# A change to a kernel

A Trainium2 kernel in raw Bass. Each change is traced through the code before it is run; then its result is given, and at the end why.

## The inputs

From the reference program:

~~~python
kernel_name = 'mk_hybrid_d1_jaxref_r8_59cd37'
~~~

The reference program's inputs, by name, type and shape:

~~~text
L0_attn_a_resid: float32 [16, 256, 128]
L0_attn_a_norm_w: float32 [128]
L0_attn_a_skip_w: float32 [256, 128]
L0_attn_a_in_w: float32 [256, 128]
L0_attn_a_conv_w: float32 [256, 1, 4]
L0_attn_a_conv_b: float32 [256]
L0_attn_a_wd1: float32 [64, 256]
L0_attn_a_wd2: float32 [256, 64]
L0_attn_a_wd2_b: float32 [256]
L0_attn_a_wb: float32 [16, 256]
L0_attn_a_wc: float32 [16, 256]
L0_attn_a_A_log: float32 [256, 16]
L0_attn_a_W_D: float32 [256]
L0_attn_a_out_w: float32 [128, 256]
L0_attn_b_W: float32 [400, 128]
L0_ffn_wqkv: float32 [2, 128, 1536]
L0_ffn_q_scale: float32 [2, 64]
L0_ffn_k_scale: float32 [2, 64]
L0_ffn_wo: float32 [2, 512, 128]
L0_ffn_ln_g: float32 [2, 128]
L0_ffn_ln_b: float32 [2, 128]
L0_ffn_w1: float32 [2, 128, 682]
L0_ffn_b1: float32 [2, 682]
L0_ffn_w2: float32 [2, 341, 128]
L0_ffn_b2: float32 [2, 128]
~~~

## The kernel

This version passes the check below. Parts that the changes do not touch are left out, as marked.

~~~python
from contextlib import ExitStack
import concourse.bass as bass
from concourse import mybir
P = 128
F32 = mybir.dt.float32
BF16 = mybir.dt.bfloat16
ALU = mybir.AluOpType
ACT = mybir.ActivationFunctionType
AX = mybir.AxisListType
NSEQ, L, D = 16, 256, 128
T = L // P
E, NS, DD, CONV = 256, 16, 64, 4
EC = E // P
GN = 2
NG = NS // GN
H, DH, W = 8, 64, 64
INNER = H * DH
HID = int(D * 4 * 2 / 3)
HC = (HID + P - 1) // P
HR = [min(P, HID - c * P) for c in range(HC)]
PH, PS = 16, 8
PG = PH // 4
LN_EPS = 1e-5
AHEAD = 2
LN_PARTS = 2
LN_PART = NSEQ // LN_PARTS
CALLS = 2
class Stream:
    def __init__(self, sem, steps):
        self.sem, self.steps = sem, steps
        self.index = {s: n for n, s in enumerate(steps)}
        assert len(self.index) == len(steps)
        self.at = 0
        self.credit = AHEAD * len(steps)
    def __call__(self, i, step):
        return (i + (AHEAD - 1)) * len(self.steps) + (self.index[step] + 1)
    def all(self, i):
        return (i + AHEAD) * len(self.steps)
    def done(self, step):
        assert self.steps[self.at % len(self.steps)] == step, (self.steps[self.at % len(self.steps)], step)
        self.at += 1
        return self.sem, 1
class Stages:
    def __init__(self, new_sem, name, order, stages):
        self.order = order.split()
        self.stage = {s: n for n, st in enumerate(stages) for s in st.split()}
        self.streams = [Stream(new_sem(f"{name}_{n}"), mine) if mine else None for n, mine in
                        enumerate([[s for s in self.order if self.stage[s] == n] for n in range(len(stages))])]
    def at(self, i, step):
        stream = self.streams[self.stage[step]]
        return stream.sem, stream(i, step)
    def done(self, step):
        return self.streams[self.stage[step]].done(step)
def run_windows(eng, stages, step, count):
    n = 1 + max(stages.stage.values())
    def window(k, parity, live):
        for s in stages.order:
            lag = stages.stage[s]
            if lag in live:
                step(s, k - lag, (parity - lag) % 2)
# ... lines 61 to 68 left out
F_STAGES = [
    "zc xT hT qk0 v0 sq0 ve0 v1 ve1 ss0 cl0 rn0 kn0 qa0 qb0 qs0 qk1 sq1 ss1 cl1 rn1 kn1 qa1 qb1 qs1 T00 "
    "Te00 T01 Te01 T10 Te10 T11 Te11",
    "s00 nm00 p00 pT000 pe000 o00 rs00 on00 s01 nm01 p01 pT010 pe010 o01 rs01 on01 s10 nm10 p10 pT100 "
    "pe100 pT101 pe101 o10 rs10 on10 s11 nm11 p11 pT110 pe110 pT111 pe111 o11 rs11 on11",
    "oT0 oe0 oT1 oe1 wo z1 sh hb st mv vv rv zb hn hnT he w1a g0 w1b g1 u1 w1c u0 w2 z2"]
F_ORDER = {
    "dve": "zc hT nm00 z1 ss0 cl0 nm01 rs00 st mv kn0 nm10 qa0 hn on00 ss1 cl1 nm11 pe101 rs01 on01 qs0 kn1 qa1 "
        "u1 rs10 on10 pe111 qs1 u0 rs11 on11 z2",
    "pe": "oT0 xT s00 oT1 qk0 wo pT000 v0 s01 sh o00 v1 s10 pT010 qk1 pT100 s11 pT101 hnT o01 w1a pT110 o10 w1b "
        "pT111 T00 w1c T01 o11 T10 w2 T11",
    "act": "oe0 oe1 p00 sq0 ve0 pe000 hb p01 pe010 p10 sq1 ve1 pe100 he p11 g0 pe110 g1 Te00 Te01 Te10 Te11",
    "pool": "rn0 vv rv qb0 rn1 qb1 zb"}
P_STAGES = [
    "zc xT xTe g abs min exp ln lg cum hg hi r1 mid mid2 lo hgT he v vc q0 qc0 q1 qc1 k0 kc0 k1 kc1",
    "bc00 e00 s00 ab00 u00 m00 rm00 p00 pT00 pe00 o00 bc01 e01 s01 ab01 u01 m01 rm01 p01 pT01 pe01 o01 "
    "bc02 e02 s02 ab02 u02 m02 rm02 p02 pT02 pe02 o02 bc03 e03 s03 ab03 u03 m03 rm03 p03 pT03 pe03 o03 "
    "bc10 e10 s10 ab10 u10 m10 rm10 p10 pT10 pe10 o10 bc11 e11 s11 ab11 u11 m11 rm11 p11 pT11 pe11 o11 "
    "bc12 e12 s12 ab12 u12 m12 rm12 p12 pT12 pe12 o12 bc13 e13 s13 ab13 u13 m13 rm13 p13 pT13 pe13 o13 "
    "ot0",
    "ot1 OT0 rn0 y0 OT1 rn1 y1 x"]
P_ORDER = {
    "dve": "ot1 zc u00 m00 rn0 rm00 y0 u01 m01 rn1 y1 u02 m02 rm01 pe00 min u03 rm02 pe01 m03 lg cum rm03 hg hi "
        "u10 pe02 m10 he rm10 u11 vc r1 pe03 m11 rm11 u12 m12 ot0 pe10 u13 rm12 pe11 m13 mid mid2 rm13 pe12 kc0 pe13 "
        "lo kc1",
    "pe": "bc00 s00 OT0 bc01 s01 OT1 bc02 s02 xT bc03 g s03 bc10 pT00 s10 o00 pT01 s11 o01 pT02 hgT bc11 s12 pT03 v "
        "bc12 s13 o02 o03 pT10 bc13 q0 pT11 o10 q1 pT12 o11 k0 pT13 o12 k1 o13",
    "act": "e00 ab00 e01 ab01 e02 xTe p00 ab02 abs e03 ab03 p01 exp ln ab10 p02 e10 ab11 p03 e11 ab12 e12 p10 "
        "ab13 p11 e13 qc0 p12 qc1 p13",
    "pool": "x"}
M_STAGES = [
    "sq me rr xr xT xTe xe xs skip gate u bc ue hi r1 mid2 mid lo z abs exp ln delta xx dx",
    "bB0 bC0 a0 c0 bx0 h0 hc0 y0 bB1 bC1 a1 c1 bx1 h1 hc1 y1 bB2 bC2 a2 c2 bx2 h2 hc2 y2 bB3 bC3 a3 c3 bx3 h3 hc3 y3 "
    "bB4 bC4 a4 c4 bx4 h4 hc4 y4 bB5 bC5 a5 c5 bx5 h5 hc5 y5 bB6 bC6 a6 c6 bx6 h6 hc6 y6 bB7 bC7 a7 c7 bx7 h7 hc7 y7",
    "ys yg out x"]
M_ORDER = {
    "dve": "ys bx0 xr h0 bx1 yg h1 bx2 x h2 bx3 h3 bx4 h4 bx5 ue h5 bx6 h6 r1 bx7 h7 lo delta",
    "pe": "bB0 bC0 bB1 xT bC1 bB2 xe bC2 bB3 out y0 skip bC3 bB4 u bc bC4 bB5 y1 bC5 bB6 y2 z y3 bC6 bB7 bC7 y4 y5 y6 y7",
    "act": "sq a0 c0 a1 c1 xTe a2 c2 a3 xs gate c3 a4 c4 hi a5 a6 c5 abs exp c6 mid2 mid a7 ln c7",
    "pool": "me rr hc0 hc1 hc2 hc3 hc4 hc5 hc6 xx hc7 dx"}
def run_layers(eng, stages, step, count):
    n = 1 + max(stages.stage.values())
    assert n == 3 and count % 2 == 0
    def window(k, parity, live, layer_of):
        for s in stages.order:
            lag = stages.stage[s]
            if lag in live:
                layer = layer_of(lag)
                step(s, layer, k - lag - layer * count, (parity - lag) % 2)
    for k in (1, 2):
        window(k, k % 2, range(k), lambda lag: 0)
    for layer in range(2):
        with eng.Fori(0, (count - 2) // 2) as p:
            for b in (1, 0):
                window(2 * p + (layer * count + 4 - b), b, range(n), lambda lag: layer)
        if layer == 0:
            for k in (count + 1, count + 2):
                window(k, k % 2, range(n), lambda lag: int(k - lag > count))
    for k in (2 * count + 1, 2 * count + 2):
        window(k, k % 2, range(k - 2 * count, n), lambda lag: 1)
def build(nc, ins, out):
    with ExitStack() as ctx:
        def sb(name, shape, dt=F32):
            return ctx.enter_context(nc.sbuf_tensor(name, shape, dt))
        m_ctx = ExitStack()
        def m_sb(name, shape, dt=F32):
            return m_ctx.enter_context(nc.sbuf_tensor(name, shape, dt))
        def sem(name):
            return ctx.enter_context(nc.semaphore(name))
        bank = [ctx.enter_context(nc.psum_tensor(f"bank{n}", [P, 512], F32)) for n in range(2)]
        pair = [ctx.enter_context(nc.psum_tensor(f"pair{n}", [P, 1024], F32)) for n in range(3)]
        X = sb("X", [P, NSEQ, L])
        Z = sb("Z", [P, NSEQ, L])
        ident = sb("ident", [P, P])
        identb = sb("identb", [P, P], BF16)
        sel = sb("sel", [96, 32, P], BF16)
# ... lines 145 to 160 left out
        stored = sem("stored")
        consts = [(ident[:], "ident"), (identb[:], "identb"), (sel[:], "sel"), (band[:], "band"), (tri[:], "tri"),
                  (shift[:], "shift"), (carry[:], "carry")]
        mw = dict(
# ... lines 165 to 169 left out
        m_A = sb("m_A", [P, EC, NS])
        m_a = sb("m_a", [P, 2, GN, EC, L])
        pe_m, act_m, dve_m, pool_m = (Stages(sem, "m_" + e, M_ORDER[e], M_STAGES) for e in ("pe", "act", "dve", "pool"))
        ln_stats, ln_z = sem("ln_stats"), sem("ln_z")
        ln_moments, ln_var, ln_centred, ln_rstd = (sem("ln_" + n) for n in ("moments", "var", "centred", "rstd"))
# ... lines 175 to 183 left out
        f_p = sb("f_p", [P, T, 4, L])
        pe_f, act_f, dve_f, pool_f = (Stages(sem, "f_" + e, F_ORDER[e], F_STAGES) for e in ("pe", "act", "dve", "pool"))
        f_first, f_last = ["wqkv", "qs"], ["wo", "w1", "w2", "b2", "lg", "lb", "b1"]
        assert sorted(fw) == sorted(f_first + f_last)
        f_first_loaded = sem("f_first_loaded")
        f_last_loaded = sem("f_last_loaded")
        f_table = sem("f_table")
        zeroed = sem("zeroed")
        x_done = sem("x_done")
        pw = dict(wqk=sb("p_wqk", [P, 2, PG, P]), wv=sb("p_wv", [P, D]), wg=sb("p_wg", [P, PH]))
        consts += [(t[:], "p_" + n) for n, t in pw.items()]
        p_v = sb("p_v", [P, 2, T, PH, 32])
        p_g3 = sb("p_g3", [96, 2, L], BF16)
        m_taps = m_sb("m_taps", [P, CONV, E])
        consts += [(m_taps[:], "m_taps")]
        m_inc = m_sb("m_inc", [P, CONV, E])
        m_xT = m_sb("m_xT", [P, CONV - 1 + L])
        m_sq = m_sb("m_sq", [P, T, P])
        m_ss = m_sb("m_ss", [P, T])
        m_rr = m_sb("m_rr", [P, T])
        m_xr = m_sb("m_xr", [P, T, P])
        m_xs = m_sb("m_xs", [P, 2, EC, L])
        m_gate = m_sb("m_gate", [P, 2, EC, L])
        m_u = m_sb("m_u", [DD + 1, L])
        m_r = m_sb("m_r", [96, L])
        m_mid = m_sb("m_mid", [96, L], BF16)
        m_bc = m_sb("m_bc", [96, 2, L], BF16)
        m_t = m_sb("m_t", [P, 3, EC, L])
        m_delta = m_sb("m_delta", [P, 2, EC, L])
        m_dx = m_sb("m_dx", [P, 2, EC, L])
        m_xx = m_sb("m_xx", [P, 2, L])
        m_h = m_sb("m_h", [P, 2, GN, EC, L])
        m_c = m_sb("m_c", [P, 2, GN, L])
        m_hc = m_sb("m_hc", [P, 2, GN, EC, L])
        m_y = m_sb("m_y", [P, EC, L])
        m_yg = m_sb("m_yg", [P, EC, L])
        m_ctx.close()
        f_zc = m_sb("f_zc", [P, L])
        f_z1 = m_sb("f_z1", [P, L])
        f_sq = m_sb("f_sq", [P, 2 * INNER])
        f_ss = m_sb("f_ss", [P, 2 * H])
        f_cs = m_sb("f_cs", [P, 2 * H])
        f_rn = m_sb("f_rn", [P, 2 * H])
        f_kn = m_sb("f_kn", [P, 2, 2 * H, DH])
        f_qa = m_sb("f_qa", [P, 2, 2 * H, DH])
        f_qb = m_sb("f_qb", [P, 2, 2 * H, DH])
        f_qT = m_sb("f_qT", [P, 2, H, L])
        f_kT = m_sb("f_kT", [P, 2, H // 2, L])
        f_nm = m_sb("f_nm", [P, 2, 4])
        f_pT = m_sb("f_pT", [P, 2, 8, P])
        f_rs = m_sb("f_rs", [P, 4])
        f_o = m_sb("f_o", [P, 2, T, H, DH])
        f_oT = m_sb("f_oT", [P, INNER // P, L])
        f_hb = m_sb("f_hb", [P, T, P])
        f_st = m_sb("f_st", [P, T, 6])
        f_mv = m_sb("f_mv", [P, T, 2])
        f_ve = m_sb("f_ve", [P, T])
        f_rv = m_sb("f_rv", [P, T])
        f_hn = m_sb("f_hn", [P, T, P])
        f_hnT = m_sb("f_hnT", [P, L])
        f_g = m_sb("f_g", [P, HC, L])
        f_u = m_sb("f_u", [P, HC, L])
        f_zb = m_sb("f_zb", [P, L])
        m_ctx.close()
        p_zc = sb("p_zc", [P, L])
        p_xT = sb("p_xT", [P, L])
        p_qT = sb("p_qT", [P, 2, PH, L])
# ... lines 251 to 259 left out
        p_rm = sb("p_rm", [P, 2, 4])
        p_p = sb("p_p", [P, 2, 4, L])
        p_pT = sb("p_pT", [P, 2, 8, P])
        p_oT = sb("p_oT", [P, T, PG, P])
        p_rn = sb("p_rn", [P, T, PH])
        p_y = sb("p_y", [P, T, PH, PS])
        pe_p, act_p, dve_p, pool_p = (Stages(sem, "p_" + e, P_ORDER[e], P_STAGES) for e in ("pe", "act", "dve", "pool"))
        def credit(eng, *streams):
            for s in streams:
                for t in s.streams if isinstance(s, Stages) else [s]:
                    if t:
                        eng.sem_inc(t.sem, t.credit)
        def half(t, k):
            return t[:, 512 * k:512 * k + 512]
        m_x_ps = half(pair[0], 0).rearrange("p (c l) -> p c l", c=EC)
        m_xT_ps = bank[0][:, 0:L]
        m_u_ps = bank[0][0:DD, 0:L]
        m_bc_ps = bank[0][64:96, L:2 * L]
        m_y_ps = bank[1][:].rearrange("p (c l) -> p c l", c=EC)
        m_bx_ps = pair[2][:].rearrange("p (n c l) -> p n c l", n=GN, c=EC)
        def m_bcast(g, k):
            return (half(pair[0], 1) if k else half(pair[1], g % 2)).rearrange("p (n l) -> p n l", n=GN)
        def seq(t, i):
            return t[:, i - 1, :]
        def tiles(ap):
            return ap.rearrange("p (t d) -> p t d", t=T)
        def m_before(stages, i, step, g, back):
            return stages.at(i if g >= back else i - 1, f"{step}{(g - back) % NG}")
        M_LAST = NG - 1
        def m_pe(pe, s, i, b):
            k, g = s.rstrip("0123456789"), int("0" + s[len(s.rstrip("0123456789")):])
            if s == "xT":
                pe.wait_ge(*dve_m.at(i, "xr"))
                pe.wait_ge(*dve_m.at(i - 1, "lo"))
                for t in range(T):
                    mm = nc.tensor.transpose(m_xT_ps[:, t * P:t * P + P], m_xr[:, t, :], ident[:])
            elif s == "xe":
                pe.wait_ge(*act_m.at(i, "xTe"))
                pe.wait_ge(const_set, 15)
                pe.wait_ge(*dve_m.at(i - 1, "delta"))
                for c in range(EC):
                    for j in range(CONV):
                        mm = nc.tensor.matmul(m_x_ps[:, c, :], m_inc[:, j, c * P:c * P + P], m_xT[:, j:j + L],
                                              start=j == 0, stop=j == CONV - 1)
            elif s == "skip":
                pe.wait_ge(*act_m.at(i, "xs"))
                for c in range(EC):
                    mm = nc.tensor.matmul(m_x_ps[:, c, :], mw["skip_w"][:, c * P:c * P + P], m_xT[:, CONV - 1:],
                                          start=True, stop=True)
            elif s == "u" or s == "bc":
                pe.wait_ge(*act_m.at(i, "xs"))
                o, w = (m_u_ps, mw["wd1"]) if s == "u" else (m_bc_ps, mw["wbc"])
                for c in range(EC):
                    mm = nc.tensor.matmul(o, w[:, c, :], m_xs[:, b, c, :], start=c == 0, stop=c == EC - 1)
            elif s == "z":
                pe.wait_ge(const_set, 16)
                pe.wait_ge(*dve_m.at(i, "ue"))
                pe.wait_ge(*act_m.at(i, "gate"))
                for c in range(EC):
                    mm = nc.tensor.matmul(m_x_ps[:, c, :], mw["wd2"][:, c * P:c * P + P], m_u[:], start=True, stop=True)
            elif k == "bB" or k == "bC":
                pe.wait_ge(*dve_m.at(i, "lo"))
                pe.wait_ge(*(m_before(dve_m, i, "bx", g, 2) if k == "bB" else m_before(act_m, i, "c", g, 1)))
                c = "BC".index(k[1])
                for n in range(GN):
                    mm = nc.tensor.matmul(m_bcast(g, c)[:, n, :], sel[:, c * NS + g * GN + n, :], m_bc[:, b, :],
                                          start=True, stop=True)
            elif k == "y":
                pe.wait_ge(*pool_m.at(i, f"hc{g}"))
                if g == 0:
                    pe.wait_ge(*dve_m.at(i - 1, "x"))
                for n in range(GN):
                    mm = nc.tensor.matmul(bank[1][:], ident[:], m_hc[:, g % 2, n].rearrange("p c l -> p (c l)"),
                                          start=g == 0 and n == 0, stop=g == NG - 1 and n == GN - 1)
            elif s == "out":
                pe.wait_ge(*dve_m.at(i, "yg"))
                for t in range(T):
                    for c in range(EC):
                        mm = nc.tensor.matmul(bank[1][:, t * P:t * P + P], m_yg[:, c, t * P:t * P + P],
                                              mw["out_w"][:, c, :], start=c == 0, stop=c == EC - 1)
            mm.then_inc(*pe_m.done(s))
        def m_act(act, s, i, b, z_at):
            k, g = s.rstrip("0123456789"), int("0" + s[len(s.rstrip("0123456789")):])
            if s == "sq":
                act.wait_ge(*pool_m.at(i - 1, "me"))
                for t in range(T):
                    op = nc.scalar.activation(m_sq[:, t, :], tiles(seq(Z, z_at))[:, t, :], ACT.Square,
                                              accum_out=m_ss[:, t:t + 1])
            elif s == "xTe":
                act.wait_ge(*pe_m.at(i, "xT"))
                act.wait_ge(*pe_m.at(i - 1, "skip"))
                op = nc.scalar.activation(m_xT[:, CONV - 1:], m_xT_ps, ACT.Copy, scale=mw["norm_w"][:])
            elif s == "gate":
                act.wait_ge(*pe_m.at(i, "skip"))
                act.wait_ge(*dve_m.at(i - 2, "yg"))
                op = nc.scalar.activation(m_gate[:, b], m_x_ps, ACT.Silu)
                nc.scalar.preload_act_table_set("natural_log_exp_and_others")
            elif s == "xs":
                act.wait_ge(*pe_m.at(i, "xe"))
                act.wait_ge(*dve_m.at(i - 2, "ys"))
                for c in range(EC):
                    op = nc.scalar.activation(m_xs[:, b, c, :], m_x_ps[:, c, :], ACT.Silu, bias=mw["conv_b"][:, c:c + 1])
            elif s == "hi":
                act.wait_ge(*pe_m.at(i, "bc"))
                act.wait_ge(*pe_m.at(i - 2, f"bB{M_LAST}"))
                act.wait_ge(*pe_m.at(i - 2, f"bC{M_LAST}"))
                op = nc.scalar.activation(m_bc[64:96, b], m_bc_ps, ACT.Copy)
            elif s == "mid2":
                act.wait_ge(*dve_m.at(i, "r1"))
                op = nc.scalar.activation(m_bc[32:64, b], m_r[64:96], ACT.Copy)
            elif s == "mid":
                act.wait_ge(*dve_m.at(i - 1, "lo"))
                op = nc.scalar.activation(m_mid[64:96], m_r[64:96], ACT.Copy)
            elif s == "abs":
                act.wait_ge(*pe_m.at(i, "z"))
                op = nc.scalar.activation(m_t[:, 0], m_x_ps, ACT.Abs)
            elif s == "exp":
                act.wait_ge(*act_m.at(i, "abs"))
                op = nc.scalar.activation(m_t[:, 1], m_t[:, 0], ACT.Exp, scale=-1.0)
            elif s == "ln":
                act.wait_ge(*act_m.at(i, "exp"))
                act.wait_ge(*dve_m.at(i - 1, "delta"))
                op = nc.scalar.activation(m_t[:, 2], m_t[:, 1], ACT.Ln, bias=ones[:, 0:1])
            elif k == "a":
                act.wait_ge(const_set, 14)
                act.wait_ge(*dve_m.at(i, "delta"))
                act.wait_ge(*m_before(dve_m, i, "h", g, 2))
                for n in range(GN):
                    for c in range(EC):
                        op = nc.scalar.activation(m_a[:, g % 2, n, c, 1:L], m_delta[:, b, c, 1:L], ACT.Exp,
                                                  scale=m_A[:, c, g * GN + n:g * GN + n + 1])
            elif k == "c":
                act.wait_ge(*pe_m.at(i, f"bC{g}"))
                act.wait_ge(*m_before(pool_m, i, "hc", g, 2))
                op = nc.scalar.activation(m_c[:, g % 2], m_bcast(g, 1), ACT.Copy)
            op.then_inc(*act_m.done(s))
        def m_dve(dve, s, i, b, z_at):
            k, g = s.rstrip("0123456789"), int("0" + s[len(s.rstrip("0123456789")):])
            if s == "xr":
                dve.wait_ge(*pool_m.at(i, "rr"))
                dve.wait_ge(*pe_m.at(i - 1, "xT"))
                for t in range(T):
                    op = nc.vector.tensor_scalar(m_xr[:, t, :], tiles(seq(Z, z_at))[:, t, :], m_rr[:, t:t + 1],
                                                 float(D) ** 0.5, ALU.mult, ALU.mult)
            elif s == "ue":
                dve.wait_ge(*pe_m.at(i, "u"))
                dve.wait_ge(*pe_m.at(i - 1, "z"))
                op = nc.vector.tensor_copy(m_u[0:DD], m_u_ps)
            elif s == "r1":
                dve.wait_ge(*act_m.at(i, "hi"))
                dve.wait_ge(*act_m.at(i - 1, "mid"))
                op = nc.vector.tensor_tensor(m_r[64:96], m_bc_ps, m_bc[64:96, b], ALU.subtract)
            elif s == "lo":
                dve.wait_ge(*act_m.at(i, "mid2"))
                dve.wait_ge(*act_m.at(i, "mid"))
                op = nc.vector.tensor_tensor(m_bc[0:32, b], m_r[64:96], m_mid[64:96], ALU.subtract)
            elif s == "delta":
                dve.wait_ge(*act_m.at(i, "ln"))
                dve.wait_ge(*act_m.at(i - 2, f"a{M_LAST}"))
                op = nc.vector.scalar_tensor_tensor(out=m_delta[:, b], in0=m_x_ps, scalar=0.0, in1=m_t[:, 2],
                                                    op0=ALU.max, op1=ALU.add)
            elif k == "bx":
                dve.wait_ge(*pe_m.at(i, f"bB{g}"))
                dve.wait_ge(*pool_m.at(i, "dx"))
                dve.wait_ge(*m_before(dve_m, i, "h", g, 1))
                op = nc.vector.tensor_tensor(m_bx_ps, m_dx[:, b].unsqueeze(1).broadcast_to([P, GN, EC, L]),
                                             m_bcast(g, 0).unsqueeze(2).broadcast_to([P, GN, EC, L]), ALU.mult)
            elif k == "h":
                dve.wait_ge(*dve_m.at(i, f"bx{g}"))
                dve.wait_ge(*act_m.at(i, f"a{g}"))
                dve.wait_ge(*m_before(pool_m, i, "hc", g, 2))
                flat = "p n c l -> p (n c l)"
                op = nc.vector.tensor_tensor_scan(m_h[:, g % 2].rearrange(flat), m_a[:, g % 2].rearrange(flat),
                                                  pair[2][:], 0.0, ALU.mult, ALU.add)
            elif s == "ys":
                dve.wait_ge(*pe_m.at(i, f"y{M_LAST}"))
                for c in range(EC):
                    op = nc.vector.scalar_tensor_tensor(out=m_y[:, c, :], in0=m_xs[:, b, c, :], scalar=mw["W_D"][:, c:c + 1],
                                                        in1=m_y_ps[:, c, :], op0=ALU.mult, op1=ALU.add)
            elif s == "yg":
                dve.wait_ge(*dve_m.at(i, "ys"))
                dve.wait_ge(*pe_m.at(i - 1, "out"))
                op = nc.vector.tensor_tensor(m_yg[:], m_y[:], m_gate[:, b], ALU.mult)
            elif s == "x":
                dve.wait_ge(*pe_m.at(i, "out"))
                dve.wait_ge(*pool_m.at(i, "xx"))
                op = nc.vector.tensor_tensor(seq(X, z_at), m_xx[:, b], bank[1][:, 0:L], ALU.add)
            op.then_inc(*dve_m.done(s))
        def m_pool(pool, s, i, b, z_at):
            k, g = s.rstrip("0123456789"), int("0" + s[len(s.rstrip("0123456789")):])
            if s == "me":
                pool.wait_ge(*act_m.at(i, "sq"))
                pool.wait_ge(*dve_m.at(i - 1, "xr"))
                op = nc.gpsimd.tensor_tensor(m_rr[:], m_ss[:], eps_sum[:], ALU.add)
            elif s == "rr":
                pool.wait_ge(*pool_m.at(i, "me"))
                op = nc.gpsimd.tensor_tensor(m_rr[:], m_rr[:], mhalf[:, 0:T], ALU.pow)
            elif s == "xx":
                pool.wait_ge(*dve_m.at(i - 2, "x"))
                op = nc.gpsimd.tensor_tensor(m_xx[:, b], seq(X, z_at), seq(Z, z_at), ALU.add)
            elif s == "dx":
                pool.wait_ge(*dve_m.at(i, "delta"))
                pool.wait_ge(*dve_m.at(i - 2, f"bx{M_LAST}"))
                op = nc.gpsimd.tensor_tensor(m_dx[:, b], m_delta[:, b], m_xs[:, b], ALU.mult)
            elif k == "hc":
                pool.wait_ge(*dve_m.at(i, f"h{g}"))
                pool.wait_ge(*act_m.at(i, f"c{g}"))
                pool.wait_ge(*m_before(pe_m, i, "y", g, 2))
                for n in range(GN):
                    op = nc.gpsimd.tensor_tensor(m_hc[:, g % 2, n], m_h[:, g % 2, n],
                                                 m_c[:, g % 2, n].unsqueeze(1).broadcast_to([P, EC, L]), ALU.mult)
            op.then_inc(*pool_m.done(s))
        def ln_dve(dve, k, ready):
            dve.wait_ge(*ready)
            for i in range(NSEQ):
                for t in range(T):
                    op = nc.vector.bn_stats(lst[:, i, t, :], tiles(X[:, i, :])[:, t, :])
                op.then_inc(ln_stats, 1)
            for half_ in range(LN_PARTS):
                dve.wait_ge(ln_stats, k * NSEQ + (half_ + 1) * LN_PART)
                for i in range(half_ * LN_PART, (half_ + 1) * LN_PART):
                    for t in range(T):
                        op = nc.vector.bn_aggr(lmv[:, i, t, :], lst[:, i, t, :])
                op.then_inc(ln_moments, 1)
            for half_ in range(LN_PARTS):
                q = slice(half_ * LN_PART, (half_ + 1) * LN_PART)
                x, z = (v[:, q, :].rearrange("p i (t d) -> p (i t) d", t=T) for v in (X, Z))
                wide = [P, LN_PART * T, D]
                dve.wait_ge(ln_moments, k * LN_PARTS + half_ + 1)
                nc.vector.tensor_tensor(z, x, lmv[:, q, :, 0].rearrange("p i t -> p (i t)").unsqueeze(2)
                                        .broadcast_to(wide), ALU.subtract).then_inc(ln_centred, 1)
                dve.wait_ge(ln_centred, k * LN_PARTS + half_ + 1)
                dve.wait_ge(ln_rstd, k * LN_PARTS + half_ + 1)
                nc.vector.tensor_tensor(z, z, lrs[:, q, :].rearrange("p i t -> p (i t)").unsqueeze(2)
                                        .broadcast_to(wide), ALU.mult).then_inc(ln_z, LN_PART)
        def ln_pool(pool, k):
            for half_ in range(LN_PARTS):
                q = slice(half_ * LN_PART, (half_ + 1) * LN_PART)
                pool.wait_ge(ln_moments, k * LN_PARTS + half_ + 1)
                nc.gpsimd.tensor_tensor(lve[:, q, :], lmv[:, q, :, 1], eps[:].rearrange("p (i t) -> p i t", t=T),
                                        ALU.add).then_inc(ln_var, 1)
                pool.wait_ge(ln_var, k * LN_PARTS + half_ + 1)
                nc.gpsimd.tensor_tensor(lrs[:, q, :].rearrange("p i t -> p (i t)"),
                                        lve[:, q, :].rearrange("p i t -> p (i t)"),
                                        mhalf[:, 0:LN_PART * T], ALU.pow).then_inc(ln_rstd, 1)
        QK = pair[0][:].rearrange("p (x h d) -> p (x h) d", x=2, h=H)
        SC = pair[1][:].rearrange("p (j k) -> p j k", j=4)
        PT_PS = half(pair[2], 0)
        O_PS = half(pair[2], 1)
        KEYS = [(0, P), (P - W, L)]
        def slot(h):
            return (h % 2) * 2 + (h // 2) % 2
        def part_before(t, g):
            return (f"{t}{g - 1}" if g else f"{t - 1}1", 0) if (t, g) != (0, 0) else ("11", 1)
        def f_pe(pe, s, i, b, n):
            k, a = s.rstrip("0123456789"), [int(x) for x in s[len(s.rstrip("0123456789")):]]
            if s == "xT":
                pe.wait_ge(*dve_f.at(i, "zc"))
                pe.wait_ge(*act_f.at(i - 1, "Te11"))
                for t in range(T):
                    mm = nc.tensor.transpose(bank[0][:, t * P:t * P + P], f_zc[:, t * P:t * P + P], ident[:])
            elif k == "qk":
                t, = a
# ... lines 523 to 536 left out
            elif k == "T":
# ... lines 538 to 540 left out
                for c in range(4):
                    h = x * H + 2 * c
                    mm = nc.tensor.transpose(bank[0][:, c * P:c * P + P],
                                             f_qa[:, t, h:h + 2, :].rearrange("p h d -> p (h d)"), ident[:])
            elif k == "s":
                t, g = a
# ... lines 547 to 558 left out
            elif k == "pT":
# ... lines 560 to 566 left out
                for j in range(4):
                    mm = nc.tensor.transpose(PT_PS[:, j * P:j * P + P], f_p[:, t, j, y * P:y * P + P], ident[:])
            elif k == "o":
                t, g = a
# ... lines 571 to 579 left out
            elif k == "oT":
# ... lines 581 to 583 left out
                for c in range(4):
                    mm = nc.tensor.transpose(bank[1][:, c * P:c * P + P],
                                             f_o[:, b, t, 2 * c:2 * c + 2, :].rearrange("p h d -> p (h d)"), ident[:])
            elif s == "wo":
                pe.wait_ge(f_last_loaded, 16 * len(f_last) * n)
# ... lines 589 to 599 left out
            elif s == "hnT":
                pe.wait_ge(*dve_f.at(i, "hn"))
                for t in range(T):
                    mm = nc.tensor.transpose(bank[1][:, t * P:t * P + P], f_hn[:, t, :], ident[:])
            elif k == "w1a" or k == "w1b" or k == "w1c":
                todo = {"w1a": ((1, 0), (1, 1)), "w1b": ((1, 2), (0, 2)), "w1c": ((0, 0), (0, 1))}[k]
                pe.wait_ge(*{"w1a": act_f.at(i, "he"), "w1b": act_f.at(i, "g0"), "w1c": dve_f.at(i, "u1")}[k])
# ... lines 607 to 617 left out
        def f_act(act, s, i, b):
            k, a = s.rstrip("0123456789"), [int(x) for x in s[len(s.rstrip("0123456789")):]]
            if k == "sq":
                t, = a
# ... lines 622 to 629 left out
            elif k == "Te":
# ... lines 631 to 633 left out
                T_PS = bank[0][:].rearrange("p (c k) -> p c k", c=4)
# ... lines 635 to 662 left out
            elif s == "he":
                act.wait_ge(*pe_f.at(i, "hnT"))
                op = nc.scalar.activation(f_hnT[:], bank[1][:, 0:L], ACT.Identity, bias=fw["lb"][:], scale=fw["lg"][:])
            elif s == "g0" or s == "g1":
                act.wait_ge(*pe_f.at(i, "w1a" if s == "g0" else "w1b"))
                for n, c in ((0, 0), (1, 1)) if s == "g0" else ((0, 2),):
# ... lines 669 to 671 left out
        def rotary_table(dve, n):
# ... lines 673 to 683 left out
            op.then_inc(f_table, 1)
        def f_dve(dve, s, i, b, z_at, n):
            k, a = s.rstrip("0123456789"), [int(x) for x in s[len(s.rstrip("0123456789")):]]
            if s == "kn0" and isinstance(z_at, int) and z_at == 1:
                rotary_table(dve, n)
            if s == "zc":
                dve.wait_ge(*pe_f.at(i - 1, "xT"))
                op = nc.vector.tensor_scalar(f_zc[:], seq(Z, z_at), 1.0, None, ALU.mult)
            elif s == "hT":
                dve.wait_ge(*pe_f.at(i, "xT"))
                dve.wait_ge(*pe_f.at(i - 1, "qk1"))
                dve.wait_ge(*pe_f.at(i - 1, "v1"))
                nc.vector.tensor_copy(f_hT[0:64, :], bank[0][0:64, 0:L])
                op = nc.vector.tensor_copy(f_hT[64:128, 1:L], bank[0][64:128, 0:L - 1])
            elif k == "ss":
                t, = a
                dve.wait_ge(*act_f.at(i, f"sq{t}"))
                op = nc.vector.tensor_reduce(f_ss[:], f_sq[:].rearrange("p (h d) -> p h d", h=2 * H), AX.X, ALU.add)
            elif k == "cl":
                t, = a
# ... lines 704 to 719 left out
            elif k == "qs":
                t, = a
                dve.wait_ge(*dve_f.at(i, f"qa{t}"))
                dve.wait_ge(*pool_f.at(i, f"qb{t}"))
                op = nc.vector.tensor_tensor(f_qa[:, t], f_qa[:, t], f_qb[:, t], ALU.add)
            elif k == "nm":
                t, g = a
# ... lines 727 to 745 left out
            elif s == "z1":
                dve.wait_ge(*pe_f.at(i, "wo"))
                dve.wait_ge(*pool_f.at(i - 1, "zb"))
                dve.wait_ge(*act_f.at(i - 1, "hb"))
                op = nc.vector.tensor_tensor(f_z1[:], seq(Z, z_at), bank[1][:, 0:L], ALU.add)
            elif s == "st":
                dve.wait_ge(*act_f.at(i, "hb"))
# ... lines 753 to 760 left out
            elif s == "hn":
                dve.wait_ge(*pool_f.at(i, "rv"))
                dve.wait_ge(*pe_f.at(i - 1, "hnT"))
                for t in range(T):
                    op = nc.vector.tensor_scalar(f_hn[:, t, :], f_hb[:, t, :], f_mv[:, t, 0:1], f_rv[:, t:t + 1],
                                                 ALU.subtract, ALU.mult)
            elif s == "u0" or s == "u1":
                dve.wait_ge(*(act_f.at(i, "g1") if s == "u1" else pe_f.at(i, "w1c")))
                for n, c in ((0, 0), (1, 1)) if s == "u0" else ((1, 2),):
                    r = HR[c]
                    op = nc.vector.scalar_tensor_tensor(out=f_u[0:r, c, :], in0=bank[1][0:r, n * L:n * L + L],
                                                        scalar=fw["b1"][0:r, 0, c:c + 1], in1=f_g[0:r, c, :],
                                                        op0=ALU.add, op1=ALU.mult)
            elif s == "z2":
                dve.wait_ge(*pe_f.at(i, "w2"))
                dve.wait_ge(*pool_f.at(i, "zb"))
                op = nc.vector.tensor_tensor(seq(Z, z_at), f_zb[:], bank[1][:, 0:L], ALU.add)
            op.then_inc(*dve_f.done(s))
        def f_pool(pool, s, i, b):
            k, a = s.rstrip("0123456789"), [int(x) for x in s[len(s.rstrip("0123456789")):]]
            if k == "rn":
                t, = a
                pool.wait_ge(*dve_f.at(i, f"cl{t}"))
                pool.wait_ge(*(dve_f.at(i, "kn0") if t else dve_f.at(i - 1, "kn1")))
                op = nc.gpsimd.tensor_tensor(f_rn[:], f_cs[:], mhalf[:], ALU.pow)
            elif k == "qb":
                t, = a
                pool.wait_ge(*dve_f.at(i, f"kn{t}"))
                pool.wait_ge(*dve_f.at(i - 1, f"qs{t}"))
                for e in range(2):
                    o = slice(32 * e, 32 * e + 32)
                    op = nc.gpsimd.tensor_tensor(
                        f_qb[:, t, :, o].rearrange("p (x h) d -> p x h d", x=2),
                        f_kn[:, t, :, 32 - 32 * e:64 - 32 * e].rearrange("p (x h) d -> p x h d", x=2),
                        f_tab[:, t, :, 1, o].unsqueeze(2).broadcast_to([P, 2, H, 32]), ALU.mult)
            elif s == "vv":
                pool.wait_ge(*dve_f.at(i, "mv"))
                op = nc.gpsimd.tensor_tensor(f_ve[:], f_mv[:, :, 1], eps[:, 0:T], ALU.add)
            elif s == "rv":
                pool.wait_ge(*pool_f.at(i, "vv"))
                op = nc.gpsimd.tensor_tensor(f_rv[:], f_ve[:], mhalf[:, 0:T], ALU.pow)
            elif s == "zb":
                pool.wait_ge(*dve_f.at(i, "z1"))
                pool.wait_ge(*dve_f.at(i - 1, "z2"))
                op = nc.gpsimd.tensor_tensor(tiles(f_zb[:]), tiles(f_z1[:]),
                                             fw["b2"][:].unsqueeze(1).broadcast_to([P, T, D]), ALU.add)
            op.then_inc(*pool_f.done(s))
        def p_head(g, j):
            return 4 * g + j
        def p_place(g, j):
            return 2 * (g // 2) + j % 2, 2 * (g % 2) + j // 2
        OT_PS = bank[1][:].rearrange("p (g q) -> p g q", g=PG)
        O_HEADS = bank[0][:].rearrange("p (h d) -> p h d", h=PH)
        def p_before(stages, i, step, t, g, back):
            n = PG * t + g - back
            return stages.at(i if n >= 0 else i - 1, f"{step}{n % (T * PG) // PG}{n % PG}")
        P_LAST = f"{T - 1}{PG - 1}"
        def p_pe(pe, s, i, b):
            k, a = s.rstrip("0123456789"), [int(x) for x in s[len(s.rstrip("0123456789")):]]
            if s == "xT":
                pe.wait_ge(*dve_p.at(i, "zc"))
                pe.wait_ge(*dve_p.at(i - 1, "kc1"))
                pe.wait_ge(*dve_p.at(i - 2, "y1"))
                for t in range(T):
                    mm = nc.tensor.transpose(bank[0][:, t * P:t * P + P], p_zc[:, t * P:t * P + P], ident[:])
            elif s == "g":
                pe.wait_ge(*act_p.at(i, "xTe"))
                mm = nc.tensor.matmul(bank[0][0:PH, 0:L], pw["wg"][:], p_xT[:], start=True, stop=True)
            elif s == "hgT":
                pe.wait_ge(*dve_p.at(i, "hg"))
                for t in range(T):
                    mm = nc.tensor.matmul(bank[0][:, t * PH:t * PH + PH], p_hg[:, t * P:t * P + P], ident[0:PH, 0:PH],
                                          start=True, stop=True)
            elif s == "v":
                pe.wait_ge(*dve_p.at(i, "he"))
                for t in range(T):
                    mm = nc.tensor.matmul(bank[0][:, t * P:t * P + P], p_xT[:, t * P:t * P + P], pw["wv"][:],
                                          start=True, stop=True)
            elif k == "q" or k == "k":
                y, = a
                pe.wait_ge(*{"q0": dve_p.at(i, "vc"), "q1": act_p.at(i, "qc0"), "k0": act_p.at(i, "qc1"),
                             "k1": dve_p.at(i, "kc0")}[s])
                for g in range(2):
                    mm = nc.tensor.matmul(bank[0][:, g * L:g * L + L], pw["wqk"][:, "qk".index(k), 2 * y + g, :], p_xT[:],
                                          start=True, stop=True)
            elif k == "bc":
                t, g = a
                n = P * (t + 1)
                pe.wait_ge(*dve_p.at(i, "lo"))
                pe.wait_ge(*p_before(act_p, i, "e", t, g, 1))
                for j in range(4):
# ... lines 852 to 864 left out
            elif k == "pT":
# ... lines 866 to 868 left out
                for j in range(4):
                    for y in range(t + 1):
                        mm = nc.tensor.transpose(pair[2][:, (4 * y + j) * P:(4 * y + j) * P + P],
                                                 p_p[:, g % 2, j, y * P:y * P + P], ident[:])
            elif k == "o":
                t, g = a
# ... lines 875 to 881 left out
            elif k == "OT":
                t, = a
                pe.wait_ge(*dve_p.at(i, "ot1"))
                pe.wait_ge(*(dve_p.at(i, "y0") if t else dve_p.at(i, "ot0")))
                for g in range(PG):
                    mm = nc.tensor.transpose(bank[0][:, g * P:g * P + P], p_oT[:, t, g, :], ident[:])
            mm.then_inc(*pe_p.done(s))
        def p_act(act, s, i, b):
            k, a = s.rstrip("0123456789"), [int(x) for x in s[len(s.rstrip("0123456789")):]]
            if s == "xTe":
                act.wait_ge(*pe_p.at(i, "xT"))
                act.wait_ge(*pe_p.at(i - 1, "v"))
                act.wait_ge(*pe_p.at(i - 1, "k1"))
# ... lines 895 to 913 left out
            elif k == "e":
                t, g = a
                n = P * (t + 1)
                act.wait_ge(*pe_p.at(i, f"bc{t}{g}"))
                act.wait_ge(*dve_p.at(i, "he"))
                act.wait_ge(*p_before(dve_p, i, "u", t, g, 2))
# ... lines 920 to 938 left out
            op.then_inc(*act_p.done(s))
        def p_dve(dve, s, i, b, z_at):
            k, a = s.rstrip("0123456789"), [int(x) for x in s[len(s.rstrip("0123456789")):]]
            if s == "zc":
                dve.wait_ge(ln_z, 3 * NSEQ)
                dve.wait_ge(*pe_p.at(i - 1, "xT"))
                op = nc.vector.tensor_scalar(p_zc[:], seq(Z, z_at), 1.0, None, ALU.mult)
            elif s == "min":
# ... lines 947 to 960 left out
            elif s == "hi":
                dve.wait_ge(*dve_p.at(i, "hg"))
                dve.wait_ge(*pe_p.at(i - 2, "bc" + P_LAST))
                op = nc.vector.tensor_copy(p_g3[0:PH, b], p_hg[:])
            elif s == "r1":
                dve.wait_ge(*dve_p.at(i, "hi"))
                op = nc.vector.tensor_tensor(p_t[:, 4], p_hg[:], p_g3[0:PH, b], ALU.subtract)
            elif s == "mid":
                dve.wait_ge(*dve_p.at(i, "r1"))
                op = nc.vector.tensor_copy(p_mid[:], p_t[:, 4])
            elif s == "mid2":
                dve.wait_ge(*dve_p.at(i, "r1"))
                op = nc.vector.tensor_copy(p_g3[32:32 + PH, b], p_t[:, 4])
            elif s == "lo":
# ... lines 975 to 1030 left out
        def p_pool(pool, s, i, b, x_at):
            pool.wait_ge(*dve_p.at(i, "y1"))
            nc.gpsimd.tensor_tensor(seq(X, x_at), seq(X, x_at), p_y[:].rearrange("p t h d -> p (t h d)"),
                                    ALU.add).then_inc(*pool_p.done(s))
        block = ctx.enter_context(nc.Block())
        @block.sync
# ... lines 1037 to 1059 left out
        NC = len(consts)
        @block.tensor
        def _(pe):
            credit(pe, pe_m, pe_f, pe_p)
            pe.wait_ge(loaded, 16 * NC)
            run_windows(pe, pe_m, lambda s, i, b: m_pe(pe, s, i, b), NSEQ)
            for call in range(CALLS):
                if call:
                    run_windows(pe, pe_p, lambda s, i, b: p_pe(pe, s, i, b), NSEQ)
                run_layers(pe, pe_f, lambda s, layer, at, b: f_pe(pe, s, (2 * call + layer) * NSEQ + at, b,
                                                                  2 * call + layer + 1), NSEQ)
# ... lines 1071 to 1086 left out
        def _(dve):
# ... lines 1088 to 1097 left out
            for call in range(CALLS):
# ... lines 1099 to 1105 left out
                for half_ in range(LN_PARTS):
                    q = slice(half_ * LN_PART, (half_ + 1) * LN_PART)
                    nc.vector.tensor_tensor(X[:, q, :], X[:, q, :], Z[:, q, :], ALU.add).then_inc(x_done, LN_PART)
                if call == 0:
                    ln_dve(dve, 2, (x_done, NSEQ))
        @block.gpsimd
        def _(pool):
            credit(pool, pool_m, pool_f, pool_p)
            nc.gpsimd.memset(ones[:], 1.0).then_inc(const_set, 1)
            nc.gpsimd.memset(mhalf[:], -0.5).then_inc(const_set, 1)
            nc.gpsimd.memset(m_xT[:, 0:CONV - 1], 0.0).then_inc(const_set, 1)
            nc.gpsimd.memset(m_a[:, :, :, :, 0:1], 0.0).then_inc(const_set, 1)
            nc.gpsimd.memset(f_hT[:, 0:1], 0.0).then_inc(const_set, 1)
            nc.gpsimd.memset(f_v[:, :, :, :, DH:DH + 1].rearrange("p b t h d -> p (b t) h d"), 1.0).then_inc(const_set, 1)
            nc.gpsimd.memset(f_p[:], 0.0).then_inc(const_set, 1)
            nc.gpsimd.memset(p_v[:, :, :, :, 0:PS + 1].rearrange("p b t h d -> p (b t) h d"), 1.0).then_inc(const_set, 1)
            nc.gpsimd.memset(p_v[:, :, :, :, PS + 1:].rearrange("p b t h d -> p (b t) h d"), 0.0).then_inc(const_set, 1)
            nc.gpsimd.memset(p_g3[:], 0.0).then_inc(const_set, 1)
            nc.gpsimd.memset(eps[:], LN_EPS).then_inc(const_set, 1)
            nc.gpsimd.memset(eps_sum[:], LN_EPS * D).then_inc(const_set, 1)
            pool.wait_ge(const_set, 12)
            ln_pool(pool, 0)
            run_windows(pool, pool_m, lambda s, i, b: m_pool(pool, s, i, b, i), NSEQ)
            ln_pool(pool, 1)
            for call in range(CALLS):
                if call:
                    run_windows(pool, pool_p, lambda s, i, b: p_pool(pool, s, i, b, i), NSEQ)
                    ln_pool(pool, 3)
                pool.wait_ge(*(pool_p.at(NSEQ, "x") if call else dve_m.at(NSEQ, "x")))
                for b in range(2):
                    nc.gpsimd.memset(f_qT[:, b], 0.0).then_inc(zeroed, 1)
                run_layers(pool, pool_f, lambda s, layer, at, b: f_pool(pool, s, (2 * call + layer) * NSEQ + at, b), NSEQ)
                if call == 0:
                    pool.wait_ge(*dve_f.at(2 * NSEQ, "z2"))
                    for b in range(2):
                        nc.gpsimd.memset(p_qT[:, b], 0.0).then_inc(zeroed, 1)
                    ln_pool(pool, 2)
def shape_constants(np, bf16):
# ... lines 1144 to 1171 left out
    def chunks(w):
        return w.reshape(-1, P, w.shape[-1]).transpose(1, 0, 2)
    def col(v):
        return v.reshape(-1, P).T
# ... lines 1176 to 1211 left out
def kernel(**inputs):
# ... lines 1213 to 1220 left out
    for name, v in arrays.items():
        v = np.ascontiguousarray(v)
        feeds[f"in_{name}"] = v
        ins[name] = nc.dram_tensor(f"in_{name}", v.shape, mb.dt.from_np(v.dtype), kind="ExternalInput").ap()
    out = nc.dram_tensor("out_x", (NSEQ, L, D), F32, kind="ExternalOutput").ap()
# ... lines 1226 to 1229 left out
~~~

## The check

Each version is built for the chip and then run in the instruction-level simulator with its race detector on. The run must end, and the outputs must be finite and agree with the reference within bounds. A version can fail by a data race, a semaphore race, a deadlock, NaN or inf, wrong values, a read of memory that it has not written, or a refusal by the build. The simulator fills memory that was never written with NaN and refuses most reads of bytes that still belong to an earlier tile.

## Change 1, to the kernel above

~~~diff
--- before.py
+++ after.py
@@ -290,6 +290,8 @@
             k, g = s.rstrip("0123456789"), int("0" + s[len(s.rstrip("0123456789")):])
             if s == "xT":
                 pe.wait_ge(*dve_m.at(i, "xr"))
+                if not isinstance(i, int) or i > 2:
+                    pe.wait_ge(*dve_m.at(i - 2, "x"))
                 pe.wait_ge(*dve_m.at(i - 1, "lo"))
                 for t in range(T):
                     mm = nc.tensor.transpose(m_xT_ps[:, t * P:t * P + P], m_xr[:, t, :], ident[:])
@@ -327,15 +329,17 @@
             elif k == "y":
                 pe.wait_ge(*pool_m.at(i, f"hc{g}"))
                 if g == 0:
-                    pe.wait_ge(*dve_m.at(i - 1, "x"))
+                    pe.wait_ge(*dve_m.at(i - 1, "ys"))
                 for n in range(GN):
                     mm = nc.tensor.matmul(bank[1][:], ident[:], m_hc[:, g % 2, n].rearrange("p c l -> p (c l)"),
                                           start=g == 0 and n == 0, stop=g == NG - 1 and n == GN - 1)
             elif s == "out":
                 pe.wait_ge(*dve_m.at(i, "yg"))
+                if not isinstance(i, int) or i < NSEQ:
+                    pe.wait_ge(*dve_m.at(i + 1, "lo"))
                 for t in range(T):
                     for c in range(EC):
-                        mm = nc.tensor.matmul(bank[1][:, t * P:t * P + P], m_yg[:, c, t * P:t * P + P],
+                        mm = nc.tensor.matmul(bank[0][:, t * P:t * P + P], m_yg[:, c, t * P:t * P + P],
                                               mw["out_w"][:, c, :], start=c == 0, stop=c == EC - 1)
             mm.then_inc(*pe_m.done(s))
         def m_act(act, s, i, b, z_at):
@@ -443,7 +447,7 @@
             elif s == "x":
                 dve.wait_ge(*pe_m.at(i, "out"))
                 dve.wait_ge(*pool_m.at(i, "xx"))
-                op = nc.vector.tensor_tensor(seq(X, z_at), m_xx[:, b], bank[1][:, 0:L], ALU.add)
+                op = nc.vector.tensor_tensor(seq(X, z_at), m_xx[:, b], bank[0][:, 0:L], ALU.add)
             op.then_inc(*dve_m.done(s))
         def m_pool(pool, s, i, b, z_at):
             k, g = s.rstrip("0123456789"), int("0" + s[len(s.rstrip("0123456789")):])
~~~

### Trace

1. The hunks in order.
   - `xT` in `m_pe` gains `pe.wait_ge(*dve_m.at(i - 2, "x"))`, except for integer i of 2 or less.
   - `y0` now waits for `ys` of i-1 instead of `x` of i-1 (PSUM `bank[1]`).
   - `out` gains a wait for `lo` of i+1, except for integer i = NSEQ, and writes `bank[0][:, 0:256]` instead of `bank[1]`.
   - `x` in `m_dve` reads `bank[0][:, 0:L]`.
   - No tensor or semaphore is added.

2. Semaphore arithmetic. `M_STAGES[2]` is "ys yg out x", so the DVE stage-2 stream holds ys, yg, x in `M_ORDER` order, giving length 3. `credit` adds 2·3 = 6. `at(i, "x")` is (i+1)·3+3: 6 for i = 0, met by the credit, and 9 for i = 1, met only by the real `x` of item 1. The credit therefore covers i = 0 and i = -1 only.

3. Window placement. `run_windows` calls `step(s, k - lag, ...)` in `stages.order`. Window 3 contains stage 0 of item 3, stage 1 of item 2 and stage 2 of item 1. On PE the order is "bB0 bC0 bB1 xT bC1 bB2 xe bC2 bB3 out y0 skip ...". The loop bounds of `run_windows` are left out, but the order and lag are printed.

4. The `out` operands. Output is [128, 128] per t, so columns 0:256 of `bank[0]` are a legal fp32 PSUM target within one 2 KiB bank. `x` takes one PSUM input and one SBUF input, which is legal for VectorE.

5. Does `out` overwrite `m_xT_ps` before ScalarE reads it? In window k, `xT` of k writes columns 0:256. `xe` of k then waits for `act_m.at(i, "xTe")` on PE before `out` of k-2 is issued. This closes.

6. Does `out` of k-2 destroy `m_u_ps` or `m_bc_ps` of item k-1, through its data or the bits that `start` clears? Those are read by `ue`, `hi` and `r1`. `out` waits for `lo` of k-1, a later step than `ue` and `r1` in the same DVE stage-0 stream; `lo` also needs `mid2`, which needs `r1`, which needs `hi`. In window 3 this is `lo` of item 2, issued by DVE in window 2. In window 17 it is `lo` of 16; in window 18, i = 16 is meant to skip the wait. The reads are covered.

7. Does `y0` of k-1 still respect `bank[1]`? Its only stage-2 reader is now `ys` of k-2, which reads `m_y_ps`; `y0` waits for exactly that. `out` no longer touches `bank[1]`. Closed.

8. Is `u` of k held behind `x` of k-2, now that both use `bank[0]` columns 0:256? After `out`, PE meets `y0` (ys, hc0), `skip` (xs), `bC3` (c2), `bB4` (bx2), `u` (xs). DVE order is "... h1 bx2 x h2 ...", so bx2 precedes `x`. ScalarE passes a3 before `xs`, which needs only h1. None of these reaches `x`, so a write-after-read conflict is possible if both are ever reached. The Trainium skill's PSUM page also calls simultaneous access to one bank and quadrant by two engines a collision.

9. Is the new `xT` wait satisfiable? Windows 1 and 2: with integer i it is skipped; if i were a loop value, i-2 would be -1 or 0 and the credit would pass it. Window 3: i = 3, and the wait is `dve_m.at(1, "x")`, value 9. Whether i is 3 or a loop value, the guard leaves the wait in. Who raises the stream to 9? Only `x` of item 1, in DVE's window 3, which begins with `dve.wait_ge(*pe_m.at(i, "out"))` for i = 1.

10. Where is `out` of item 1? On PE in window 3, six steps after `xT`. PE sits in the wait of `xT` of item 3 and cannot issue `out` of item 1. DVE cannot complete `x` of item 1 without it, so the stream stops at 8 at most (ys and yg done). The cycle is `xT(3)` → `x(1)` → `out(1)` → `xT(3)` through PE program order. No other increment feeds that stream: `credit` is one-time and `done` is called once per step. Timing does not alter this.

11. Ranking. The conflict of step 8 needs an `x` to run, and the first one is behind the cycle, so it is never reached. The cycle is certain on every schedule, in the third window of the first phase. The forecast is a hang with PE held at `xT` of item 3.

Verdict before the run: it deadlocks (chance of passing: 2 in 100).

### Result

The version deadlocked.

~~~text
DeadlockException: Deadlock detected!
simulate(): machine quiescent with 5 timeline(s) still parked — deadlock:
  Core 0: PE waits for DVE, DVE waits for PE.
  The program has branches, so an instruction said to be still to come may never run.
  Core 0: PE is stuck at I-367 (EventSemaphore, just before kernel.py:297): m_dve_2 (Sem111) is 8 and must be >= 9. DVE I-9585 (TensorScalarPtr, kernel.py:441) adds 1 on each pass of its loop, and DVE is stuck in that loop at I-9668; 11 more instructions would add to it.
  Core 0: DVE is stuck at I-9668 (EventSemaphore, just before kernel.py:429): m_pe_1 (Sem105) is 75 and must be >= 77. PE I-342 (Matmult, kernel.py:327) adds 1 on each pass of its loop, and PE is stuck in that loop at I-367; 71 more instructions would add to it.
  Core 0: ACT is stuck at I-6176 (RegisterAlu, just before kernel.py:398): m_pe_1 (Sem105) is 75 and must be >= 76. PE I-342 (Matmult, kernel.py:327) adds 1 on each pass of its loop, and PE is stuck in that loop at I-367; 71 more instructions would add to it.
  Core 0: SP is stuck at I-105 (EventSemaphore, just before kernel.py:1054): f_pe_0 (Sem120) is 18 and must be >= 157. PE I-848 (Matmult, kernel.py:524) would add 1, but comes 280 instructions after I-367, where PE is stuck; 143 more instructions would add to it.
  Core 0: PL is stuck at I-14205 (RegisterAlu, just before kernel.py:473): m_act_1 (Sem108) is 51 and must be >= 52. ACT I-6151 (Activation, kernel.py:393) adds 1 on each pass of its loop, and ACT is stuck in that loop at I-6176; 47 more instructions would add to it.
~~~

## Trying a fix

Steps 9 and 10 found this cycle: PE holds at `xT` of item 3 with `m_dve_2` 8 of 9, and the missing increment is `x` of item 1. Moving the wait to `u`, after `out`, breaks it and mends step 8's conflict.

~~~diff
--- before.py
+++ after.py
@@ -291,6 +291,4 @@
             if s == "xT":
                 pe.wait_ge(*dve_m.at(i, "xr"))
-                if not isinstance(i, int) or i > 2:
-                    pe.wait_ge(*dve_m.at(i - 2, "x"))
                 pe.wait_ge(*dve_m.at(i - 1, "lo"))
                 for t in range(T):
@@ -311,4 +309,6 @@
             elif s == "u" or s == "bc":
                 pe.wait_ge(*act_m.at(i, "xs"))
+                if s == "u":
+                    pe.wait_ge(*dve_m.at(i - 2, "x"))
                 o, w = (m_u_ps, mw["wd1"]) if s == "u" else (m_bc_ps, mw["wbc"])
                 for c in range(EC):
~~~

In window k, `out` of k-2 now precedes the wait, and DVE reaches `x` needing nothing from `u` onward. Items 1 and 2 are met by the credit of 6. The next `xT` follows `u` in PE order, so it is covered; in the tail, `out` of 16 waits for `yg` of 16, which follows `x` of 15. The remaining risk is the left-out loop bounds and the handover of `bank[0]` to the next phase, where `zc` likely follows the last `x`. Chance of passing: 88 in 100.

The patched version passed the check.

The run confirms that the patched version ends without a race or wrong values; it was not run on a chip. The patch cures the fault and keeps `out` in `bank[0]`. The try is wrong that the move mends step 8's conflict: it was not open before, because `xT` held `u` back too. Once the wait leaves `xT`, it must still stand before `u`. The forecast's word on `zc` rested on left-out lines. `skip`, also after `out`, could carry the wait; that was not run.

## Why change 1 failed

The rule comes from the code and the message: each engine issues in program order, so a wait that the credit does not meet, placed before a step that its producer needs, can never end when no other increment feeds the stream. Before the change `out` and `x` used `bank[1]`, and `y0` waited for `x`, so `xT` shared no bank region with an unread `out`. A chip would hang too, since the semaphore waits can never be met; that was not run.

The trace in hindsight. The trace's forecast was right. Steps 9 and 10 decided it. Step 8 is false in its conclusion: PE issues `u` of item k after `xT` of item k, and for every k of 3 or more that `xT` waits for `x` of item k-2, so `u` could never overtake that read in the failing version. The conflict could arise only if the wait in `xT` were dropped with nothing in its place while `out` and `x` stayed in `bank[0]`. The patched version waits at `u` instead, and passed; no run had `out` in `bank[0]` without this wait.

The message adds that DVE parks earlier than the `out` wait, at `bx2` of item 2. It needs `bB2`, 3·24+5 = 77, while PE has issued only bB0, bC0 and bB1 of that window, 72+3 = 75. This is a second arm of the same cycle, which the trace did not list; `bB2` too stands behind `xT`. The order of the windows comes from left-out lines of `run_windows`; the printed `k - lag` and the message's counts of 8, 75 and 77 agree with the windows assumed.

To carry over. When a wait is added to an engine that issues in order, list every step of that engine that the awaited increment needs, directly or through steps that stand ahead of its producer on another engine. Check that each such step is issued before the new wait, unless the initial credit meets the wait.
